# A change to a kernel

A Trainium2 kernel in raw Bass. Each change is traced through the code before it is run; then its result is given, and at the end why.

## The inputs

From the reference program:

~~~python
kernel_name = 'mk_xattn_ffn_d1_seqx_r2_94b504'
~~~

The reference program's inputs, by name, type and shape:

~~~text
x: float32 [32, 256, 512]
ctx_1024: float32 [32, 256, 512]
mask_BxS2_bf1: bool [32, 256]
mask_BxSxS2_bk0: bool [32, 256, 256]
L0_xattn_Wq: float32 [512, 512]
L0_xattn_Wk: float32 [512, 512]
L0_xattn_Wv: float32 [512, 512]
L0_xattn_Wo: float32 [512, 512]
L0_ffn_tile_sigs: float32 [8, 32]
L0_ffn_W: float32 [8, 512, 512]
L0_ffn_b: float32 [8, 512]
~~~

## The kernel

This version passes the check below. Parts that the changes do not touch are left out, as marked.

~~~python
from contextlib import ExitStack
import numpy as np
import concourse.bass as bass
from concourse import mybir
F32 = mybir.dt.float32
F32R = mybir.dt.float32r
I32 = mybir.dt.int32
U32 = mybir.dt.uint32
U8 = mybir.dt.uint8
ALU = mybir.AluOpType
ACT = mybir.ActivationFunctionType
AX = mybir.AxisListType
P = 128
B, S, DM = 32, 256, 512
H, DH = 16, 32
KC = DM // P
HG = P // DH
BK = 64
# ... lines 19 to 24 left out
NE, DP = 8, 32
PB = P // B
NR = (S + NE * (PB - 1)) // PB
OOB = 1 << 20
def wait_alone(eng, sem, value, passed):
    wait(eng, sem, value)
    if not isinstance(value, int):
        eng.sem_inc(passed, 1)
def wait(eng, sem, value):
    if isinstance(value, int) and value <= 0:
        return
    eng.wait_ge(sem, value)
# ... lines 37 to 59 left out
        self.groups = B // nb
# ... lines 61 to 78 left out
        self.groups = B // self.nb
        self.tiles = self.groups * self.c
def kernel_program(nc, x, x_t, ctx_t, mask, pad, wq, wk, wv, wo, sigs_t, wf, bf, ident_d, route_d, pe_t, out):
    x1 = nc.dram_tensor("x1_scratch", (B * S, DM + 2), F32, kind="Internal").ap()
    top = ExitStack()
    with top:
        def sb(name, shape, dt=F32, stack=top):
            return stack.enter_context(nc.sbuf_tensor(name, shape, dt))
        def sem(name):
            return top.enter_context(nc.semaphore(name))
        pS = top.enter_context(nc.psum_tensor("pS", [P, 2, 2 * 512], F32))
        pT = top.enter_context(nc.psum_tensor("pT", [P, 2, 512], F32))
        pA = top.enter_context(nc.psum_tensor("pA", [P, 2, 512], F32))
        ident = sb("ident", [P, P])
        neg_half = sb("neg_half", [P, 1])
        gather_rows = sb("gather_rows", [P, NR], I32)
        scatter_rows = sb("scatter_rows", [P, NR], I32)
        expert_of = sb("expert_of", [1, NR], I32)
        short_flag = sb("short_flag", [1, 1], I32)
        bias_all = sb("bias_all", [P, NE, DM])
# ... lines 99 to 132 left out
        bias_loaded = sem("bias_loaded")
# ... lines 134 to 141 left out
        def low(eng, n):
            k = "qkvo"[n]
            eng.wait_ge(w_hi_ready[n], 1)
            eng.tensor_tensor(w_lo[k][:].rearrange("p c n -> p (c n)"), w_raw[:, n, :],
                              w_hi[k][:].rearrange("p c n -> p (c n)").bitcast(F32), ALU.subtract)\
                .then_inc(w_lo_ready[n], 1)
        with nc.Block() as block:
            @block.sync
            def _(sp):
                sp.dma_start(mask_early[:], mask[0:NBLKS - 1].rearrange("k p b q j -> p k (b q j)")).then_inc(mask_loaded, 16)
                sp.dma_start(ident[:], ident_d).then_inc(consts_loaded, 16)
                sp.dma_start(route[:], route_d).then_inc(consts_loaded, 16)
                sp.dma_start(pe_sb[:], pe_t).then_inc(consts_loaded, 16)
                sp.dma_start(sig[:], sigs_t).then_inc(consts_loaded, 16)
                for n, w in enumerate((wq, wk, wv, wo)):
                    sp.dma_start(w_raw[:, n, :].rearrange("p (c n) -> p c n", c=KC),
                                 w.rearrange("(c p) n -> p c n", p=P)).then_inc(w_loaded[n], 16)
            @block.gpsimd
            def _(pool):
                pool.memset(neg_half[:], -0.5).then_inc(half_set, 1)
                low(pool, 2)
                low(pool, 3)
                pool.wait_ge(w_lo_ready[3], 1)
                pool.wait_ge(half_set, 1)
            @block.scalar
            def _(act):
                for n in (1, 2, 0, 3):
                    act.wait_ge(w_loaded[n], 16)
                    if n == 0:
                        act.wait_ge(wq_centred, KC)
                    act.copy(w_hi["qkvo"[n]][:].rearrange("p c n -> p (c n)"), w_raw[:, n, :]).then_inc(w_hi_ready[n], 1)
                for n in range(4):
                    act.wait_ge(w_hi_ready[n], 1)
            @block.vector
            def _(dve):
                step = [0]
                def done(ins):
                    step[0] += 1
                    ins.then_inc(rv, 1)
# ... lines 181 to 188 left out
                def centre_q():
                    dve.wait_ge(w_loaded[0], 16)
                    dve.wait_ge(wq_summed, 1)
                    for c in range(KC):
                        part = w_raw[:, 0, c * DM:(c + 1) * DM]
# ... lines 194 to 236 left out
            def _(pe):
                pe.wait_ge(rv, 3)
                pe.wait_ge(consts_loaded, 64)
                for h in range(2):
                    mm = pe.matmul(pA[:, h, 0:NE], pe_sb[:, h * P:(h + 1) * P], sgn[:, 2, :], start=True, stop=True)
                mm.then_inc(rp, 1)
                pe.wait_ge(early_max, 1)
                pe.matmul(pS[0:1, 0, 0:1], early[:], c_ones[:, 0:1], start=True, stop=True).then_inc(early_sum, 1)
                pe.wait_ge(w_loaded[0], 16)
                for c in range(KC):
                    mm = pe.matmul(pS[:, 1, 0:DM], c_ones, w_raw[:, 0, c * DM:(c + 1) * DM], start=(c == 0), stop=(c == KC - 1))
                mm.then_inc(wq_summed, 1)
                pe.wait_ge(rv, FOUND)
                oh = [rt[:, h, 2, :] for h in range(2)]
                pe.matmul(pA[:, 0, 256:256 + NE], c_ones, oh[0], start=True, stop=False)
                pe.matmul(pA[:, 0, 256:256 + NE], c_ones, oh[1], start=False, stop=True)
                pe.matmul(pA[:, 1, 64:64 + NE], c_before, oh[0], start=True, stop=True)
                pe.matmul(pA[:, 1, 128:128 + NE], c_ones, oh[0], start=True, stop=False)
                pe.matmul(pA[:, 1, 128:128 + NE], c_before, oh[1], start=False, stop=True).then_inc(rp, 1)
                pe.wait_ge(rv, MATCHED)
                for k in range(2 * PB):
                    h, i = divmod(k, PB)
                    mm = pe.matmul(pT[:, 0, 0:2 * NR].rearrange("p (a n) -> p a n", a=2), c_place[:, i * P:(i + 1) * P],
                                   match[:, h, :, i * NR:(i + 1) * NR], start=(k == 0), stop=(k == 2 * PB - 1))
                mm.then_inc(rp, 1)
# ... lines 262 to 292 left out
        SHORT = h = Short()
# ... lines 294 to 318 left out
        h.y_sb = sb("y", [P, 2, DM + 2], F32, st)
        h.y_stat = sb("y_stat", [P, 2, 6], F32, st)
        h.y_mom = sb("y_mom", [P, 2, 2], F32, st)
# ... lines 322 to 345 stand in the diff
        mask_in = sem("mask_in")
        ctx_hi_ready = sem("ctx_hi_ready")
        ctx_lo_ready = sem("ctx_lo_ready")
# ... lines 349 to 381 left out
        y_stored = [sem(f"y_stored_{b}") for b in range(2)]
# ... lines 383 to 390 left out
        def load_expert_set(sp, experts):
            for t in experts:
                load_expert(sp, t)
        def load_bias(sp):
            sp.dma_start(bias_all[:].rearrange("p t n -> p (t n)"),
                         bf.rearrange("(a t) n -> a (t n)", a=1).broadcast_to([P, NE * DM])).then_inc(bias_loaded, 16)
        def full_sync(sp, f):
            c = f.c
            def load_x(g, q):
# ... lines 400 to 403 left out
                sp.dma_start(f.x_sb[:, q, :], x[bass.ds(row, P), :]).then_inc(x_loaded[q], 16)
            def first_batch(g):
                return g * f.nb if isinstance(g, int) else sp.snap(g * f.nb)
            def load_ctx(g):
                b0 = first_batch(g)
                wait(sp, ctx_lo_ready, g)
                for b in range(f.nb):
                    for n in range(f.nbk):
                        sp.dma_start(f.ctx_raw[:, b * f.nbk + n, :, :],
                                     ctx_t[bass.ds(b0 + b, 1), f.first_block + n].rearrange("a p c k -> (a p) c k"))\
                            .then_inc(ctx_loaded, 16)
            def load_mask(g):
                b0 = first_batch(g)
                wait_alone(sp, bias_ready, g * c, sync_passed)
                for n in range(f.nbk):
                    sp.dma_start(f.mask_u8[:, :, n, :],
                                 mask[f.first_block + n, :, bass.ds(b0, f.nb)].rearrange("p b q k -> p (b q) k"))\
                        .then_inc(mask_in, 16)
                sp.dma_start(f.pad_u8[:], pad[:, bass.ds(b0, f.nb)].rearrange("p b q -> p (b q)")).then_inc(mask_in, 16)
            def store_y(i, q):
                row = sp.snap(i * (c * P) + q * P) if not isinstance(i, int) else i * c * P + q * P
                sp.wait_ge(y_ready, i * c + q + 1)
                sp.dma_start(x1[bass.ds(row, P), :], f.y_sb[:, q % 2, :]).then_inc(y_stored[q % 2], 16)
# ... lines 427 to 435 left out
            with sp.Fori(1, f.groups) as i:
                group(i)
            sp.wait_ge(kt_done, f.groups * f.nt)
# ... lines 439 to 445 stand in the diff
            c = f.c
            def ctx_low(g):
                wait(pool, ctx_hi_ready, g + 1)
                pool.tensor_tensor(f.ctx_lo[:].rearrange("p c s k -> p s c k"), f.ctx_raw[:],
                                   f.ctx_hi[:].bitcast(F32).rearrange("p c s k -> p s c k"), ALU.subtract)\
                    .then_inc(ctx_lo_ready, 1)
            def rstd(g, q):
                n = g * c + q
                wait_alone(pool, mom_ready, n + 1, pool_passed)
                pool.tensor_scalar(f.rstd[:, q, 0:1], f.mom[:, q, 1:2], EPS, None, ALU.add).then_inc(var_ready, 1)
# ... lines 456 to 458 left out
                pool.tensor_scalar(f.rstd[:, q, 2:3], f.mom[:, q, 0:1], f.rstd[:, q, 1:2], -1.0,
                                   ALU.mult, ALU.mult).then_inc(shift_ready, 1)
            def y_rstd(i, q):
# ... lines 462 to 465 left out
                pool.tensor_scalar(f.y_mom[:, q % 2, 1:2], f.y_mom[:, q % 2, 1:2], EPS, None, ALU.add).then_inc(y_var_ready, 1)
                pool.wait_ge(y_var_ready, n + 1)
                pool.tensor_tensor(y[:, DM + 1:DM + 2], f.y_mom[:, q % 2, 1:2], neg_half[:], ALU.pow).then_inc(y_ready, 1)
            def mask_bias(g):
                wait_alone(pool, mask_in, 16 * (f.nbk + 1) * (g + 1), pool_passed)
                pool.tensor_scalar(f.pad_big[:], f.pad_u8[:], BIG, None, ALU.mult).then_inc(pad_ready, 1)
                wait(pool, s_drained, g * (c * f.nbk))
                wait_alone(pool, pad_ready, g + 1, pool_passed)
                for q in range(c):
                    pool.tensor_scalar(f.bias[:, q].rearrange("p n k -> p (n k)"),
                                       f.mask_u8[:, q].rearrange("p n k -> p (n k)"),
                                       f.pad_big[:, q:q + 1], -BIG, ALU.mult, ALU.add).then_inc(bias_ready, 1)
# ... lines 478 to 481 left out
                mask_bias(i)
                for q in range(c):
                    y_rstd(i, q)
# ... lines 485 to 492 stand in the diff
                act.wait_ge(ctx_loaded, 16 * f.slots * (g + 1))
                wait(act, v_done, f.nt * g)
                act.copy(f.ctx_hi[:].rearrange("p c s k -> p s c k"), f.ctx_raw[:]).then_inc(ctx_hi_ready, 1)
            def xt_high(g, q):
                act.wait_ge(xt_done, g * c + q + 1)
                act.copy(f.xt_hi[:, :, q * P:(q + 1) * P], pT[:, q % 2, :].rearrange("p (c n) -> p c n", c=KC))\
                    .then_inc(xt_hi_ready, 1)
            def k_copy(g, t):
                act.wait_ge(k_done, g * f.nt + t + 1)
                act.copy(f.k_sb[:], pA[:, a_banks("K0")[0], :]).then_inc(a_drained[a_banks("K0")[0]], 1)
            def kt_copy(g, t):
                if isinstance(g, int) and g == 0:
# ... lines 505 to 507 left out
                for h in range(HG):
                    r = slice(h * DH, (h + 1) * DH)
                    src = pA[r, b, :].rearrange("p (c s k) -> p c s k", c=KC, s=2)
                    for s in range(2):
                        ins = act.copy(f.kd[r, 2 * t + s, :, (h % 2) * BK:(h % 2 + 1) * BK], src[:, :, s, :])
                ins.then_inc(a_drained[b], 1)
            def v_copy(g):
                for t in range(f.nt):
                    act.wait_ge(v_done, g * f.nt + t + 1)
                    src = pA[:, a_banks("V0")[0], :].rearrange("p (r e c) -> p r e c", r=H // 2, e=2)
                    for s in range(2):
                        for e in range(2):
                            ins = act.copy(f.vd[e * BK:(e + 1) * BK, 2 * t + s, :, e * DH:(e + 1) * DH],
                                           src[s * BK:(s + 1) * BK, :, e, :])
                    ins.then_inc(a_drained[a_banks("V0")[0]], 1)
            def q_copy(g, m):
                act.wait_ge(q_done, g * KC + m + 1)
                b = a_banks(f"Q{m}")[0]
                act.copy(f.qt[:, m, :], pA[:, b, 0:c * P]).then_inc(a_drained[b], 1)
# ... lines 527 to 536 left out
            def normalise(g, q):
                n = g * c + q
                wait(act, shift_ready, n + 1)
                wait(act, xt_done, n + 1 - c)
                act.activation(f.xn[:, q, :], f.x_sb[:, q, :], ACT.Identity, bias=f.rstd[:, q, 2:3],
                               scale=f.rstd[:, q, 1:2]).then_inc(xn_ready, 1)
            def ot_high(i, q):
                act.wait_ge(ot_done, i * c + q + 1)
                wait(act, op_done, i * c + q)
                act.copy(f.ot_hi[:].rearrange("p c n -> p (c n)"), pT[:, q % 2, :]).then_inc(ot_hi_ready, 1)
            def group(i):
                ctx_high(i)
                for q in range(c):
                    normalise(i, q)
# ... lines 551 to 559 left out
                    exps(i, q)
                    pt_copy(i, q)
                    ot_high(i, q)
# ... lines 563 to 570 stand in the diff
            dve.memset(f.vd[:], 0.0).then_inc(zeroed, 1)
            def moments(g, q):
                n = g * c + q
# ... lines 574 to 578 left out
            def xt_low(g, q):
                dve.wait_ge(xt_hi_ready, g * c + q + 1)
                t = slice(q * P, (q + 1) * P)
                dve.tensor_tensor(f.xt_lo[:, :, t], pT[:, q % 2, :].rearrange("p (c n) -> p c n", c=KC),
                                  f.xt_hi[:, :, t].bitcast(F32), ALU.subtract).then_inc(t_drained[q % 2], 2)
            def mask_scores(i, q):
# ... lines 585 to 587 left out
                for k in range(f.nbk):
# ... lines 589 to 591 left out
                    dve.tensor_tensor(f.s_sb[:, k, :].rearrange("p (h k) -> p h k", h=H),
                                      pS[:, ring, :].rearrange("p (h k) -> p h k", h=H),
                                      f.bias[:, q, k:k + 1, :].broadcast_to([P, H, BK]), ALU.add).then_inc(s_drained, 1)
# ... lines 595 to 597 left out
            def shift_scores(i, q):
                dve.wait_ge(max_ready, i * c + q + 1)
                for k in range(f.nbk):
                    t = f.s_sb[:, k, :].rearrange("p (h k) -> p h k", h=H)
                    dve.scalar_tensor_tensor(t, f.row[:, q % 2, 0, :].unsqueeze(2).broadcast_to([P, H, BK]), FLOOR, t,
                                             ALU.max, ALU.subtract).then_inc(shifted, 1)
            def row_sums(i, q):
# ... lines 605 to 607 left out
                dve.tensor_reduce(f.row[:, q % 2, 1, :], t, AX.XY, ALU.add).then_inc(sum_ready, 1)
# ... lines 609 to 627 left out
            def residual(i, q):
                b, _ = f.output_read(i, q)
                dve.wait_ge(op_done, i * c + q + 1)
                wait(dve, y_stored[q % 2], 16 * (i * (c // 2) + q // 2))
                dve.tensor_tensor(f.y_sb[:, q % 2, 0:DM], pA[:, b, :], f.x_sb[:, q, :], ALU.add).then_inc(a_drained[b], 1)
# ... lines 633 to 650 left out
                    ot_low(i, q)
                    residual(i, q)
                    y_moments(i, q)
# ... lines 654 to 660 stand in the diff
                wait(pe, t_drained[b], f.t.before(i, name, b))
            def a_free(i, name):
                b = a_banks(name)[0]
# ... lines 664 to 668 left out
            def three(dst, lhs, rhs, k, last):
                for n, (a, b) in enumerate(((0, 0), (0, 1), (1, 0))):
                    mm = pe.matmul(dst, lhs[a], rhs[b], start=(k == 0 and n == 0), stop=(last and n == 2))
                return mm
            def transpose_x(i, q):
# ... lines 674 to 676 left out
                for k in range(KC):
                    mm = pe.transpose(pT[:, b, k * P:(k + 1) * P], f.xn[:, q, k * P:(k + 1) * P], ident[:])
                mm.then_inc(xt_done, 1)
            def project_k(i, t):
                pe.wait_ge(ctx_lo_ready, i + 1)
                b = a_free(i, f"K{t}")
                s = slice(2 * t, 2 * t + 2)
                for k in range(KC):
                    mm = three(pA[:, b, :], (f.ctx_hi[:, k, s, :].rearrange("p s k -> p (s k)"),
# ... lines 686 to 782 left out
        def short_sync(sp, h):
# ... lines 784 to 800 left out
            def store_y(t):
                sp.wait_ge(y_ready, t + 1)
                sp.dma_start(x1[t * P:(t + 1) * P, :], h.y_sb[:, t % 2, :]).then_inc(y_stored[t % 2], 16)
# ... lines 804 to 814 left out
            for t in range(h.tiles):
                g, q = divmod(t, h.c)
                if q == 0 and g + 2 < h.groups:
                    load_ctx(g + 2)
                    load_xt(g + 2)
                if q == 0 and g + 1 < h.groups:
                    load_mask(g + 1)
                if 2 <= t and t + 6 < h.tiles:
                    load_x(t + 6)
                if t >= 2:
                    store_y(t - 2)
                if t == h.tiles - 5:
# ... lines 827 to 841 stand in the diff
            def ctx_low(g):
                pool.wait_ge(ctx_hi_ready, g + 1)
                pool.tensor_tensor(h.ctx_lo[:, g % 2].rearrange("p c s k -> p s c k"), h.ctx_raw[:],
                                   h.ctx_hi[:, g % 2].bitcast(F32).rearrange("p c s k -> p s c k"), ALU.subtract)\
                    .then_inc(ctx_lo_ready, 1)
            def xt_low(g):
                for k in range(KC):
                    pool.wait_ge(xt_hi_ready, KC * g + k + 1)
                    pool.tensor_tensor(h.xt_lo[:, k, :], h.xt_raw[:, k, :], h.xt_hi[:, k, :].bitcast(F32), ALU.subtract)\
                        .then_inc(xt_lo_ready, 1)
            def rstd(t):
# ... lines 853 to 855 left out
                pool.tensor_scalar(r[:, 0:1], h.mom[:, t % h.c, 1:2], EPS, None, ALU.add).then_inc(var_ready, 1)
# ... lines 857 to 859 left out
                pool.tensor_scalar(r[:, 2:3], r[:, 1:2], -SCALE, None, ALU.mult).then_inc(scale_ready, 1)
            def y_rstd(t):
# ... lines 862 to 864 left out
                pool.tensor_scalar(m[:, 1:2], m[:, 1:2], EPS, None, ALU.add).then_inc(y_var_ready, 1)
                pool.wait_ge(y_var_ready, t + 1)
                pool.tensor_tensor(y[:, DM + 1:DM + 2], m[:, 1:2], neg_half[:], ALU.pow).then_inc(y_ready, 1)
            def mask_bias(g):
                pool.wait_ge(mask_in, 32 * (g + 1))
                pool.tensor_scalar(h.pad_big[:], h.pad_u8[:], BIG, None, ALU.mult).then_inc(pad_ready, 1)
                wait(pool, s_drained, h.c * (g - 1))
                pool.wait_ge(pad_ready, g + 1)
                for q in range(h.c):
                    pool.tensor_scalar(h.bias[:, (h.c * g + q) % (2 * h.c), :], h.mask_u8[:, q, :],
                                       h.pad_big[:, q:q + 1], -BIG, ALU.mult, ALU.add).then_inc(bias_ready, 1)
            def normalise_p(t):
                pool.wait_ge(inv_ready, t + 1)
                p = h.s_sb[:, t % h.c, :].rearrange("p (h k) -> p h k", h=H)
                pool.tensor_tensor(p, p, h.row[:, t % h.c, 3, :].unsqueeze(2).broadcast_to([P, H, BK]), ALU.mult)\
# ... lines 880 to 890 left out
            for t in range(h.tiles):
                g, q = divmod(t, h.c)
                if t >= 2:
                    y_rstd(t - 2)
                if t + 2 < h.tiles:
                    rstd(t + 2)
                if q == 1 and g + 1 < h.groups:
                    mask_bias(g + 1)
                if t + 1 < h.tiles:
                    normalise_p(t + 1)
                if q == 1 and g + 2 < h.groups:
# ... lines 902 to 909 stand in the diff
            def bank(b):
                return pS[:, 1, b * 512:(b + 1) * 512]
            def ctx_high(g):
                act.wait_ge(ctx_loaded, 16 * h.nb * (g + 1))
                wait(act, v_done, g - 1)
                act.copy(h.ctx_hi[:, g % 2].rearrange("p c s k -> p s c k"), h.ctx_raw[:]).then_inc(ctx_hi_ready, 1)
            def xt_high(g):
                act.wait_ge(xt_loaded, 16 * (g + 1))
                wait(act, q_done, KC * g)
                for k in range(KC):
                    act.copy(h.xt_hi[:, k, :], h.xt_raw[:, k, :]).then_inc(xt_hi_ready, 1)
            def k_copy(g):
                act.wait_ge(k_done, g + 1)
                act.copy(h.k_sb[:], bank(0)).then_inc(q_drained[0], 1)
            def kt_copy(g):
# ... lines 925 to 927 left out
                for j in range(HG):
                    r = slice(j * DH, (j + 1) * DH)
                    src = pS[r, 1, 512:1024].rearrange("p (c s k) -> p c s k", c=KC, s=2)
                    for s in range(2):
                        ins = act.copy(h.kd[r, g % 2, s, :, (j % 2) * BK:(j % 2 + 1) * BK], src[:, :, s, :])
                ins.then_inc(q_drained[1], 1)
            def v_copy(g):
                act.wait_ge(v_done, g + 1)
                src = bank(1).rearrange("p (r e c) -> p r e c", r=H // 2, e=2)
                for s in range(2):
                    for e in range(2):
                        ins = act.copy(h.vd[e * BK:(e + 1) * BK, g % 2, s, :, e * DH:(e + 1) * DH],
                                       src[s * BK:(s + 1) * BK, :, e, :])
                ins.then_inc(q_drained[1], 1)
            def q_copy(g, m):
                act.wait_ge(q_done, KC * g + m + 1)
                act.copy(h.qt[:, g % 2, m, :], bank(m % 2)).then_inc(q_drained[m % 2], 1)
# ... lines 945 to 949 left out
            def pt_copy(t):
                for b in range(2):
                    act.wait_ge(pt_done, 2 * t + b + 1)
                    act.copy(h.pt[:, 4 * b:4 * b + 4, :].rearrange("p r n -> p (r n)"), pT[:, b, :]).then_inc(p_copied, 1)
            def ot_high(t):
                act.wait_ge(pv_done, t + 1)
                wait(act, op_done, t)
                act.copy(h.ot_hi[:].rearrange("p c n -> p (c n)"), pA[:, 0, :]).then_inc(ot_hi_ready, 1)
# ... lines 958 to 971 left out
            for t in range(h.tiles):
                g, q = divmod(t, h.c)
                pt_copy(t)
                if q == 1 and g + 2 < h.groups:
                    ctx_high(g + 2)
                if q == 2 and g + 2 < h.groups:
                    xt_high(g + 2)
                ot_high(t)
                if t + 2 < h.tiles:
                    exps(t + 2)
                if q == 0 and g + 1 < h.groups:
                    q_copy(g + 1, 1)
                    q_copy(g + 1, 2)
                if q == 1 and g + 1 < h.groups:
                    q_copy(g + 1, 3)
                if q == 2 and g + 1 < h.groups:
                    v_copy(g + 1)
                if q == 2 and g + 2 < h.groups:
                    k_copy(g + 2)
# ... lines 991 to 999 stand in the diff
            def moments(t):
                r = t % (2 * h.c)
# ... lines 1002 to 1006 left out
            def mask_scores(t):
# ... lines 1008 to 1010 left out
                dve.tensor_tensor(h.s_sb[:, t % h.c, :].rearrange("p (h k) -> p h k", h=H),
                                  pS[:, 0, :].rearrange("p (h k) -> p h k", h=H),
                                  h.bias[:, t % (2 * h.c):t % (2 * h.c) + 1, :].broadcast_to([P, H, BK]), ALU.add)\
# ... lines 1014 to 1019 left out
                dve.scalar_tensor_tensor(p, h.row[:, t % h.c, 0, :].unsqueeze(2).broadcast_to([P, H, BK]), FLOOR, p,
                                         ALU.max, ALU.subtract).then_inc(shifted, 1)
            def row_sums(t):
                row = h.row[:, t % h.c]
                dve.wait_ge(exp_ready, t + 1)
                dve.tensor_reduce(row[:, 1, :], h.s_sb[:, t % h.c, :].rearrange("p (h k) -> p h k", h=H),
                                  AX.X, ALU.add).then_inc(sum_ready, 1)
# ... lines 1027 to 1035 left out
            def residual(t):
                dve.wait_ge(op_done, t + 1)
                wait(dve, y_stored[t % 2], 16 * (t // 2))
                dve.tensor_tensor(h.y_sb[:, t % 2, 0:DM], pA[:, 1, :], h.x_sb[:, t % (2 * h.c), :], ALU.add)\
# ... lines 1040 to 1051 left out
            for t in range(h.tiles):
                if t + 1 < h.tiles:
                    row_sums(t + 1)
                if t + 2 < h.tiles:
                    mask_scores(t + 2)
                if t > 0:
                    residual(t - 1)
                ot_low(t)
                if t > 0:
# ... lines 1061 to 1069 stand in the diff
                    mm = pe.matmul(dst, lhs[a], rhs[b], start=(k == 0 and n == 0), stop=(k == KC - 1 and n == 2))
                return mm
            def free_bank(b, count):
                wait(pe, q_drained[b], count)
                return pS[:, 1, b * 512:(b + 1) * 512]
            def keys(part, g, k):
                return part[:, g % 2, k].rearrange("p s k -> p (s k)")
# ... lines 1077 to 1082 left out
            def transpose_k(g):
                dst = free_bank(1, 4 * g)
                pe.wait_ge(q_drained[0], 3 * g + 1)
                for m in range(KC):
                    mm = pe.transpose(dst[:, m * P:(m + 1) * P], h.k_sb[:, m * P:(m + 1) * P], ident[:])
# ... lines 1088 to 1149 left out
            for t in range(h.tiles):
                g, q = divmod(t, h.c)
                transpose_p(t)
                if t + 2 < h.tiles:
# ... lines 1154 to 1157 left out
                if q == 0 and g + 1 < h.groups:
                    project_q(g + 1, 1)
                    project_q(g + 1, 2)
                if q == 1 and g + 1 < h.groups:
                    project_q(g + 1, 3)
                if q == 2 and g + 1 < h.groups:
                    project_v(g + 1)
                if q == 2 and g + 2 < h.groups:
                    project_k(g + 2)
                if q == 3 and g + 2 < h.groups:
# ... lines 1168 to 1173 stand in the diff
                with eng.If(short == 1):
                    short_part(eng, SHORT)
                with eng.Else():
                    full_part(eng, FULL)
            @block.sync
            def _(sp):
                either(sp, short_sync, full_sync)
# ... lines 1181 to 1343 stand in the diff
    ang = (pos * div).astype(np.float32)
    pe = np.zeros((S, DP), np.float32)
    pe[:, 0::2] = np.sin(ang)
    pe[:, 1::2] = np.cos(ang)
    return np.ascontiguousarray(pe.T)
def route_table():
    p = np.arange(P)
    before = (p[:, None] < p[None, :]).astype(np.float32)
    slot = np.concatenate([PB * np.arange(NR) + i for i in range(PB)])
    place = np.stack([(p // B == i) for i in range(PB)]).astype(np.float32)
    rows = lambda v: np.broadcast_to(np.asarray(v, np.float32)[None, :], (P, len(v)))
    return np.ascontiguousarray(np.concatenate([
        before, np.ones((P, P)), rows(slot), rows(place.reshape(-1)), rows(np.arange(NE) - NE),
        (S * (p % B))[:, None], rows(np.arange(NR)), np.stack([p, P + p], axis=1)], axis=1), dtype=np.float32)
def kernel(**inputs):
# ... lines 1359 to 1362 left out
    ctx_t = a["ctx_1024"].reshape(B, NBLKS, BK, KC, P).transpose(0, 1, 4, 3, 2)
    mask = a["mask_BxSxS2_bk0"].reshape(B, 2, P, NBLKS, BK).transpose(3, 2, 0, 1, 4)
    pad = a["mask_BxS2_bf1"].reshape(B, 2, P).transpose(2, 0, 1)
# ... lines 1366 to 1391 left out
~~~

## The check

Each version is built for the chip and then run in the instruction-level simulator with its race detector on. The run must end, and the outputs must be finite and agree with the reference within bounds. A version can fail by a data race, a semaphore race, a deadlock, NaN or inf, wrong values, a read of memory that it has not written, or a refusal by the build. The simulator fills memory that was never written with NaN and refuses most reads of bytes that still belong to an earlier tile.

## Change 1, to the kernel above

~~~diff
--- before.py
+++ after.py
@@ -322,24 +322,27 @@
         st.close()
         attn_stack.close()
         wf_hl = sb("wf_hl", [P, NE, 2 * KC * DM], F32R)
-        EARLY = (0, 1, 2, 4, 5)
-        POOL_LOW = EARLY[:4]
-        LATE = (6, 7, 3)
+        FIRST_FREE, LATER_FREE, LAST_FREE = (0, 1, 2, 4, 5), (6, 7), (3,)
         wf_loaded = [sem(f"wf_loaded_{t}") for t in range(NE)]
         wf_hi_ready = [sem(f"wf_hi_ready_{t}") for t in range(NE)]
-        wf_lo_pool = sem("wf_lo_pool")
-        wf_lo_dve = sem("wf_lo_dve")
+        wf_lo_ready = sem("wf_lo_ready")
         def part_of(t, n):
             return wf_hl[:, t, n * KC * DM:(n + 1) * KC * DM]
         def load_expert(sp, t):
             sp.dma_start(part_of(t, 1).bitcast(F32).rearrange("p (c n) -> p c n", c=KC),
                          wf[t].rearrange("(c p) n -> p c n", p=P)).then_inc(wf_loaded[t], 16)
-        def expert_high(act, t):
-            act.wait_ge(wf_loaded[t], 16)
-            act.copy(part_of(t, 0), part_of(t, 1).bitcast(F32)).then_inc(wf_hi_ready[t], 1)
-        def expert_low(eng, t):
-            eng.wait_ge(wf_hi_ready[t], 1)
-            return eng.tensor_tensor(part_of(t, 1), part_of(t, 1).bitcast(F32), part_of(t, 0).bitcast(F32), ALU.subtract)
+        def expert_high(act, t, c):
+            if c == 0:
+                act.wait_ge(wf_loaded[t], 16)
+            part = slice(c * DM, (c + 1) * DM)
+            act.copy(part_of(t, 0)[:, part], part_of(t, 1)[:, part].bitcast(F32)).then_inc(wf_hi_ready[t], 1)
+        def expert_low(dve, t, c):
+            dve.wait_ge(wf_hi_ready[t], c + 1)
+            part = slice(c * DM, (c + 1) * DM)
+            ins = dve.tensor_tensor(part_of(t, 1)[:, part], part_of(t, 1)[:, part].bitcast(F32),
+                                    part_of(t, 0)[:, part].bitcast(F32), ALU.subtract)
+            if c == KC - 1:
+                ins.then_inc(wf_lo_ready, 1)
         zeroed = sem("zeroed")
         x_loaded = [sem(f"x_loaded_{r}") for r in range(2 * SHORT.c)]
         ctx_loaded = sem("ctx_loaded")
@@ -439,7 +442,7 @@
             sp.wait_ge(q_done, f.groups * KC)
             sp.wait_ge(v_done, f.groups * f.nt)
             sp.wait_ge(op_done, f.groups * c)
-            load_expert_set(sp, (0, 1, 2, 4, 5, 6, 7, 3))
+            load_expert_set(sp, FIRST_FREE + LATER_FREE + LAST_FREE)
             for b in range(2):
                 sp.wait_ge(y_stored[b], 16 * f.groups * c // 2)
         def full_gpsimd(pool, f):
@@ -485,8 +488,6 @@
             group(0)
             with pool.Fori(1, f.groups) as i:
                 group(i)
-            for t in POOL_LOW:
-                expert_low(pool, t).then_inc(wf_lo_pool, 1)
         def full_scalar(act, f):
             c = f.c
             def ctx_high(g):
@@ -563,8 +564,8 @@
             group(0)
             with act.Fori(1, f.groups) as i:
                 group(i)
-            for t in EARLY:
-                expert_high(act, t)
+            for n in range(KC):
+                expert_high(act, 0, n)
         def full_vector(dve, f):
             c = f.c
             dve.memset(f.kd[:], 0.0).then_inc(zeroed, 1)
@@ -654,7 +655,8 @@
             group(0)
             with dve.Fori(1, f.groups) as i:
                 group(i)
-            expert_low(dve, 5).then_inc(wf_lo_dve, 1)
+            for n in range(KC):
+                expert_low(dve, 0, n)
         def full_tensor(pe, f):
             c = f.c
             def t_free(i, name, b):
@@ -827,15 +829,15 @@
                     sp.wait_ge(kt_done, h.groups)
                     sp.wait_ge(q_done, KC * h.groups)
                     sp.wait_ge(v_done, h.groups)
-                    load_expert_set(sp, EARLY)
+                    load_expert_set(sp, FIRST_FREE)
                 if t == h.tiles - 2:
                     sp.wait_ge(s_done, h.tiles)
                     sp.wait_ge(s_drained, h.tiles)
-                    load_expert_set(sp, LATE[:2])
+                    load_expert_set(sp, LATER_FREE)
             store_y(h.tiles - 2)
             store_y(h.tiles - 1)
             sp.wait_ge(op_done, h.tiles)
-            load_expert_set(sp, LATE[2:])
+            load_expert_set(sp, LAST_FREE)
             for b in range(2):
                 sp.wait_ge(y_stored[b], 16 * h.tiles // 2)
         def short_gpsimd(pool, h):
@@ -902,8 +904,6 @@
                     ctx_low(g + 2)
                 if q == 2 and g + 2 < h.groups:
                     xt_low(g + 2)
-                if g == h.groups - 1:
-                    expert_low(pool, POOL_LOW[q]).then_inc(wf_lo_pool, 1)
             y_rstd(h.tiles - 2)
             y_rstd(h.tiles - 1)
         def short_scalar(act, h):
@@ -991,9 +991,9 @@
                 if q == 3 and g + 2 < h.groups:
                     kt_copy(g + 2)
                     q_copy(g + 2, 0)
-                if g == h.groups - 1:
-                    expert_high(act, EARLY[q])
-            expert_high(act, EARLY[4])
+                if t == h.tiles - 2:
+                    for n in range(KC):
+                        expert_high(act, 0, n)
         def short_vector(dve, h):
             dve.memset(h.kd[:, 0], 0.0).then_inc(zeroed, 1)
             dve.memset(h.vd[:, 1], 0.0).then_inc(zeroed, 1)
@@ -1061,9 +1061,10 @@
                     y_moments(t - 1)
                 if t + 3 < h.tiles:
                     moments(t + 3)
+            for n in range(KC):
+                expert_low(dve, 0, n)
             residual(h.tiles - 1)
             y_moments(h.tiles - 1)
-            expert_low(dve, EARLY[4]).then_inc(wf_lo_dve, 1)
         def short_tensor(pe, h):
             def three(dst, lhs, rhs, k):
                 for n, (a, b) in enumerate(((0, 0), (0, 1), (1, 0))):
@@ -1168,6 +1169,140 @@
                     transpose_k(g + 2)
                     project_q(g + 2, 0)
             project_o(h.tiles - 1)
+        R = 6
+        xg = sb("xg", [P, R, DM + 2])
+        xb = sb("xb", [P, 2, DM])
+        xn2 = sb("xn2", [P, 2, DM])
+        x2_hi = sb("x2_hi", [P, 2, DM], F32R)
+        x2_lo = sb("x2_lo", [P, 2, DM], F32R)
+        y2 = sb("y2", [P, 3, DM])
+        xb_ready = sem("xb_ready")
+        gathered = [sem(f"gathered_{r}") for r in range(R)]
+        xn2_ready = sem("xn2_ready")
+        x2t_done = sem("x2t_done")
+        x2_hi_ready = sem("x2_hi_ready")
+        x2_lo_ready = sem("x2_lo_ready")
+        f_done = sem("f_done")
+        y2_ready = sem("y2_ready")
+        scattered = [sem(f"scattered_{r}") for r in range(R)]
+        def experts_gpsimd(pool):
+            last_row = pool.to_reg(B * S - 1)
+            def gather(j):
+                r = j % R
+                wait(pool, y2_ready, j + 1 - R)
+                pool.indirect_dma_start(xg[:, r, :], None, x1,
+                                        bass.IndirectOffsetOnAxis(ap=gather_rows[:, j:j + 1], axis=0))\
+                    .then_inc(gathered[r], 16)
+            def scatter(j):
+                pool.wait_ge(y2_ready, j + 1)
+                pool.indirect_dma_start(out, bass.IndirectOffsetOnAxis(ap=scatter_rows[:, j:j + 1], axis=0),
+                                        y2[:, j % 3, :], None, bounds_check=last_row, oob_is_err=False)\
+                    .then_inc(scattered[j % R], 16)
+            for b in range(2):
+                pool.wait_ge(y_stored[b], 16 * SHORT.tiles // 2)
+            for j in range(R - 1):
+                gather(j)
+            for j in range(NR):
+                if j + R - 1 < NR:
+                    gather(j + R - 1)
+                scatter(j)
+            for r in range(R):
+                pool.wait_ge(scattered[r], 16 * len(range(r, NR, R)))
+        def experts_scalar(act):
+            def high(j):
+                act.wait_ge(x2t_done, j + 1)
+                wait(act, f_done, j - 1)
+                act.copy(x2_hi[:, j % 2, :], pT[:, j % 2, :]).then_inc(x2_hi_ready, 1)
+            for j in range(NR):
+                high(j)
+                t, c = divmod(KC + j, KC)
+                if t < NE:
+                    expert_high(act, t, c)
+        def experts_vector(dve):
+            def add_bias(j):
+                e = dve.value_load(expert_of[0:1, j:j + 1], min_val=0, max_val=NE - 1)
+                dve.tensor_tensor(xb[:, j % 2, :], xg[:, j % R, 0:DM],
+                                  bias_all[:, bass.ds(e, 1), :].rearrange("p a n -> p (a n)"), ALU.add)\
+                    .then_inc(xb_ready, 1)
+            def normalise(j):
+                r = j % R
+                wait(dve, x2t_done, j - 1)
+                dve.wait_ge(gathered[r], 16 * (j // R) + 16)
+                dve.tensor_scalar(xn2[:, j % 2, :], xg[:, r, 0:DM], xg[:, r, DM:DM + 1], xg[:, r, DM + 1:DM + 2],
+                                  ALU.subtract, ALU.mult).then_inc(xn2_ready, 1)
+            def low(j):
+                dve.wait_ge(x2_hi_ready, j + 1)
+                dve.tensor_tensor(x2_lo[:, j % 2, :], pT[:, j % 2, :], x2_hi[:, j % 2, :].bitcast(F32), ALU.subtract)\
+                    .then_inc(x2_lo_ready, 1)
+            def finish(j):
+                dve.wait_ge(f_done, j + 1)
+                if j >= 3:
+                    dve.wait_ge(scattered[(j - 3) % R], 16 * ((j - 3) // R) + 16)
+                dve.wait_ge(xb_ready, j + 1)
+                dve.tensor_tensor(y2[:, j % 3, :], pA[:, j % 2, :], xb[:, j % 2, :], ALU.add).then_inc(y2_ready, 1)
+            dve.wait_ge(bias_loaded, 16)
+            normalise(0)
+            low(0)
+            normalise(1)
+            add_bias(0)
+            for j in range(NR):
+                if j + 1 < NR:
+                    low(j + 1)
+                if j + 2 < NR:
+                    normalise(j + 2)
+                finish(j)
+                if j + 1 < NR:
+                    add_bias(j + 1)
+                t, c = divmod(KC + j, KC)
+                if t < NE:
+                    expert_low(dve, t, c)
+        def experts_tensor(pe):
+            def at(k, n):
+                return R * k + n, n % R, k + n // R
+            def is_block(k, n):
+                return not isinstance(k, int) or 0 <= R * k + n < NR
+            def transpose(k, n):
+                j, r, turn = at(k, n)
+                pe.wait_ge(xn2_ready, j + 1)
+                wait(pe, x2_lo_ready, j - 1)
+                for c in range(KC):
+                    mm = pe.transpose(pT[:, r % 2, c * P:(c + 1) * P], xn2[:, r % 2, c * P:(c + 1) * P], ident[:])
+                mm.then_inc(x2t_done, 1)
+            def expert(k, n):
+                j, r, turn = at(k, n)
+                e = pe.value_load(expert_of[0:1, bass.ds(j, 1)], min_val=0, max_val=NE - 1)
+                pe.wait_ge(wf_lo_ready, e + 1)
+                return e
+            def product(k, n, e):
+                j, r, turn = at(k, n)
+                wait(pe, y2_ready, j - 1)
+                pe.wait_ge(x2_lo_ready, j + 1)
+                hi, lo = x2_hi[:, r % 2, :], x2_lo[:, r % 2, :]
+                for c in range(KC):
+                    for m, (a, part) in enumerate(((hi, 0), (hi, 1), (lo, 0))):
+                        o = (part * KC + c) * DM
+                        w = wf_hl[:, bass.ds(e, 1), o:o + DM].rearrange("p a n -> p (a n)")
+                        mm = pe.matmul(pA[:, r % 2, :], a[:, c * P:(c + 1) * P], w,
+                                       start=(c == 0 and m == 0), stop=(c == KC - 1 and m == 2))
+                mm.then_inc(f_done, 1)
+            def body(k, n):
+                first = isinstance(k, int) and R * k + n == 0
+                if first:
+                    transpose(k, n + 1)
+                if is_block(k, n):
+                    e = expert(k, n)
+                if is_block(k, n + 1) and not first:
+                    transpose(k, n + 1)
+                if is_block(k, n):
+                    product(k, n, e)
+            turns = (NR - 5 - 1) // R
+            for n in range(-1, R):
+                body(0, n)
+            with pe.Fori(1, turns) as k:
+                for n in range(R):
+                    body(k, n)
+            for n in range(NR + 1 - R * turns):
+                body(turns, n)
         with nc.Block() as block:
             def either(eng, short_part, full_part):
                 short = eng.value_load(short_flag[0:1, 0:1], min_val=0, max_val=1)
@@ -1181,163 +1316,19 @@
             @block.gpsimd
             def _(pool):
                 either(pool, short_gpsimd, full_gpsimd)
+                experts_gpsimd(pool)
             @block.scalar
             def _(act):
                 either(act, short_scalar, full_scalar)
+                experts_scalar(act)
             @block.vector
             def _(dve):
                 either(dve, short_vector, full_vector)
+                experts_vector(dve)
             @block.tensor
             def _(pe):
                 either(pe, short_tensor, full_tensor)
-        R = 6
-        xg = sb("xg", [P, R, DM + 2])
-        xb = sb("xb", [P, 2, DM])
-        xn2 = sb("xn2", [P, 2, DM])
-        x2_hi = sb("x2_hi", [P, 2, DM], F32R)
-        x2_lo = sb("x2_lo", [P, 2, DM], F32R)
-        y2 = sb("y2", [P, 3, DM])
-        wf_lo_ready = sem("wf_lo_ready")
-        xb_ready = sem("xb_ready")
-        gathered = [sem(f"gathered_{r}") for r in range(R)]
-        xn2_ready = sem("xn2_ready")
-        x2t_done = sem("x2t_done")
-        x2_hi_ready = sem("x2_hi_ready")
-        x2_lo_ready = sem("x2_lo_ready")
-        f_done = sem("f_done")
-        y2_ready = sem("y2_ready")
-        scattered = [sem(f"scattered_{r}") for r in range(R)]
-        def at(k, n):
-            return R * k + n, n % R, k + n // R
-        def blocks(eng, body):
-            turns = (NR - 5 - 1) // R
-            for n in range(-5, R):
-                body(0, n)
-            with eng.Fori(1, turns) as k:
-                for n in range(R):
-                    body(k, n)
-            for n in range(NR + 1 - R * turns):
-                body(turns, n)
-        def is_block(k, n):
-            return not isinstance(k, int) or 0 <= R * k + n < NR
-        with nc.Block() as block:
-            @block.gpsimd
-            def _(pool):
-                last_row = pool.to_reg(B * S - 1)
-                def gather(j):
-                    r = j % R
-                    wait(pool, y2_ready, j + 1 - R)
-                    pool.indirect_dma_start(xg[:, r, :], None, x1,
-                                            bass.IndirectOffsetOnAxis(ap=gather_rows[:, j:j + 1], axis=0))\
-                        .then_inc(gathered[r], 16)
-                def scatter(j):
-                    pool.wait_ge(y2_ready, j + 1)
-                    pool.indirect_dma_start(out, bass.IndirectOffsetOnAxis(ap=scatter_rows[:, j:j + 1], axis=0),
-                                            y2[:, j % 3, :], None, bounds_check=last_row, oob_is_err=False)\
-                        .then_inc(scattered[j % R], 16)
-                for j in range(R - 1):
-                    gather(j)
-                for j in range(NR):
-                    if j + R - 1 < NR:
-                        gather(j + R - 1)
-                    scatter(j)
-                for r in range(R):
-                    pool.wait_ge(scattered[r], 16 * len(range(r, NR, R)))
-            @block.scalar
-            def _(act):
-                def high(k, n):
-                    j, r, turn = at(k, n)
-                    act.wait_ge(x2t_done, j + 1)
-                    wait(act, f_done, j - 1)
-                    act.copy(x2_hi[:, r % 2, :], pT[:, r % 2, :]).then_inc(x2_hi_ready, 1)
-                def body(k, n):
-                    if is_block(k, n + 1):
-                        high(k, n + 1)
-                for t in LATE:
-                    expert_high(act, t)
-                blocks(act, body)
-            @block.vector
-            def _(dve):
-                def add_bias(k, n):
-                    j, r, turn = at(k, n)
-                    e = dve.value_load(expert_of[0:1, bass.ds(j, 1)], min_val=0, max_val=NE - 1)
-                    dve.tensor_tensor(xb[:, r % 2, :], xg[:, r, 0:DM],
-                                      bias_all[:, bass.ds(e, 1), :].rearrange("p a n -> p (a n)"), ALU.add)\
-                        .then_inc(xb_ready, 1)
-                def normalise(k, n):
-                    j, r, turn = at(k, n)
-                    wait(dve, x2t_done, j - 1)
-                    dve.wait_ge(gathered[r], 16 * turn + 16)
-                    dve.tensor_scalar(xn2[:, r % 2, :], xg[:, r, 0:DM], xg[:, r, DM:DM + 1], xg[:, r, DM + 1:DM + 2],
-                                      ALU.subtract, ALU.mult).then_inc(xn2_ready, 1)
-                def low(k, n):
-                    j, r, turn = at(k, n)
-                    dve.wait_ge(x2_hi_ready, j + 1)
-                    dve.tensor_tensor(x2_lo[:, r % 2, :], pT[:, r % 2, :], x2_hi[:, r % 2, :].bitcast(F32), ALU.subtract)\
-                        .then_inc(x2_lo_ready, 1)
-                def finish(k, n):
-                    j, r, turn = at(k, n)
-                    dve.wait_ge(f_done, j + 1)
-                    if is_block(k, n - 3):
-                        _, r3, turn3 = at(k, n - 3)
-                        dve.wait_ge(scattered[r3], 16 * turn3 + 16)
-                    dve.wait_ge(xb_ready, j + 1)
-                    dve.tensor_tensor(y2[:, r % 3, :], pA[:, r % 2, :], xb[:, r % 2, :], ALU.add).then_inc(y2_ready, 1)
-                def body(k, n):
-                    if is_block(k, n + 1):
-                        low(k, n + 1)
-                    if is_block(k, n + 2):
-                        normalise(k, n + 2)
-                    if isinstance(k, int) and R * k + n == 0:
-                        expert_low(dve, LATE[1])
-                        expert_low(dve, LATE[2]).then_inc(wf_lo_ready, NE - 3)
-                    if is_block(k, n):
-                        finish(k, n)
-                    if is_block(k, n + 1):
-                        add_bias(k, n + 1)
-                dve.wait_ge(bias_loaded, 16)
-                dve.wait_ge(wf_lo_pool, 4)
-                dve.sem_inc(wf_lo_ready, 3)
-                dve.wait_ge(wf_lo_dve, 1)
-                expert_low(dve, LATE[0])
-                blocks(dve, body)
-            @block.tensor
-            def _(pe):
-                def transpose(k, n):
-                    j, r, turn = at(k, n)
-                    pe.wait_ge(xn2_ready, j + 1)
-                    wait(pe, x2_lo_ready, j - 1)
-                    for c in range(KC):
-                        mm = pe.transpose(pT[:, r % 2, c * P:(c + 1) * P], xn2[:, r % 2, c * P:(c + 1) * P], ident[:])
-                    mm.then_inc(x2t_done, 1)
-                def expert(k, n):
-                    j, r, turn = at(k, n)
-                    e = pe.value_load(expert_of[0:1, bass.ds(j, 1)], min_val=0, max_val=NE - 1)
-                    pe.wait_ge(wf_lo_ready, e + 1)
-                    return e
-                def product(k, n, e):
-                    j, r, turn = at(k, n)
-                    wait(pe, y2_ready, j - 1)
-                    pe.wait_ge(x2_lo_ready, j + 1)
-                    hi, lo = x2_hi[:, r % 2, :], x2_lo[:, r % 2, :]
-                    for c in range(KC):
-                        for m, (a, part) in enumerate(((hi, 0), (hi, 1), (lo, 0))):
-                            o = (part * KC + c) * DM
-                            w = wf_hl[:, bass.ds(e, 1), o:o + DM].rearrange("p a n -> p (a n)")
-                            mm = pe.matmul(pA[:, r % 2, :], a[:, c * P:(c + 1) * P], w,
-                                           start=(c == 0 and m == 0), stop=(c == KC - 1 and m == 2))
-                    mm.then_inc(f_done, 1)
-                def body(k, n):
-                    first = isinstance(k, int) and R * k + n == 0
-                    if first:
-                        transpose(k, n + 1)
-                    if is_block(k, n):
-                        e = expert(k, n)
-                    if is_block(k, n + 1) and not first:
-                        transpose(k, n + 1)
-                    if is_block(k, n):
-                        product(k, n, e)
-                blocks(pe, body)
+                experts_tensor(pe)
 def position_table():
     pos = np.arange(S, dtype=np.float32)[:, None]
     div = np.exp(np.arange(0, DP, 2, dtype=np.float32) * np.float32(-np.log(10000.0) / DP))
~~~

### Trace

1. The hunks in order.
- Setup: `EARLY/POOL_LOW/LATE` become `FIRST_FREE/LATER_FREE/LAST_FREE`. `wf_lo_pool` and `wf_lo_dve` go, and `wf_lo_ready` moves up. `expert_high` and `expert_low` work on one 512-column chunk c of expert t.
- Full path: the sync load order is the same list; pool loses its lows; scalar and vector handle expert 0 only.
- Short path: loads are renamed; pool loses its lows; scalar does expert 0's highs at `t == h.tiles - 2`; vector does its lows before `residual(h.tiles - 1)`.
- Expert phase: allocations (xg, xb, xn2, x2_hi, x2_lo, y2) and semaphores move before the second Block. The gpsimd, scalar and vector loops are unrolled over j; tensor keeps `Fori`.
- The third Block goes; gpsimd, scalar, vector and tensor run `experts_*` after `either`.

2. The lost barrier and x1. Can a gather read x1 before it is stored? Pool now runs `pool.wait_ge(y_stored[b], 16 * SHORT.tiles // 2)` for b = 0, 1. There are 8192/128 = 64 row tiles, so each parity makes 32 stores, or 512 counts. 512 is the final value, so no partial mix of DMAs can meet it. The Trainium skill's DMA page says the full count means that the data has landed. The full path stores the same rows, and its final wait `16 * f.groups * c // 2` has the same form. Closed.

3. Reused SBUF. xg and its neighbours are allocated after `attn_stack.close()` and may lie on attention buffers. First writer: `gather(0)`, after all y_stored. The last store needs y_ready, which needs y_mom, the residual, and op_done from `project_o`. That consumes `ot_high` and `ot_low`, which follow the probabilities and keys. The other new buffers follow: xn2 after `gathered`, x2_hi after x2t_done, xb after `normalise`, y2 after f_done. Expert 0's concurrent work touches wf_hl only, which is live beside xg. PSUM: `transpose(0,0)` waits for xn2_ready 1, also behind the gathers, so pT and pA are idle by then. Closed.

4. Expert 0. Sync at t = 59 loads `FIRST_FREE` after its waits. ACT waits `wf_loaded[0]` at t = 62 and writes four chunks, raising `wf_hi_ready[0]` to 4. DVE waits 1, 2, 3, 4 and subtracts each chunk in place; the fourth increments wf_lo_ready to 1. Could DVE block ACT's last `ot_high(63)`? `ot_low(63)` stands before the new lows in DVE order, and ACT's highs at t = 62 need only the load, so no cycle forms. Only chunk 3 signals: VectorE's queue is strict FIFO by the Trainium skill, and the four instructions precede the signalled completion in that pipeline. Closed.

5. Buffers in the expert phase. `gather(j + 5)` waits `y2_ready >= j`; its slot (j + 5) % 6 = (j - 1) % 6 was last read for block j - 1, whose `finish` gives y2_ready j. j = 0: gather(5), fresh slot. j = 30: gather(35), slot 5, after block 29. j = 64: gather(69), the last, since NR = (256 + 24)//4 = 70. `finish(j)` waits for scatter j - 3 before rewriting y2 slot j % 3. `add_bias(j + 1)` reads an xg slot already waited for by `normalise`, and `finish` waits xb_ready. Closed.

6. PE trip structure. turns = 64//6 = 10. `body(0,-1)` transposes block 0; `body(0,0)` transposes 1, loads e, and multiplies; Fori covers blocks 6 to 59; the tail n = 0 to 10 covers 60 to 69 and stops at `is_block`. Seventy blocks, matching the unrolled engines. Register use of the seventy DVE `value_load` calls cannot be totalled from the printed lines.

7. Who provides experts 1 to 7? ACT and DVE take `t, c = divmod(KC + j, KC)`. j = 0 gives (1,0); j = 3 gives (1,3); j = 13 gives (4,1); j = 27 gives (7,3). The last chunk of expert t comes at j = 4t - 1. ACT itself moves on: `high(j)` needs x2t_done j + 1 and f_done j - 1. LAST_FREE expert 3 is wanted at j = 8 and its load depends on nothing in this phase.

8. The DVE order inside trip j is `finish(j)` and only then `expert_low(dve, t, c)`. `finish(j)` executes `dve.wait_ge(f_done, j + 1)`. PE's product for block j first executes `pe.wait_ge(wf_lo_ready, e + 1)`. So before product j, DVE can have passed only trips 0 to j - 1, leaving wf_lo_ready = 1 + floor(j/4) up to 8. Is e <= floor(j/4) guaranteed?

9. Values. With e = 0 for blocks 0 to 3 and e = 1 from block 4 or later, wf_lo_ready is 2 at block 4 and PE passes. If expert 0 owns three blocks, block 3 has e = 1: PE waits for 2, DVE waits in `finish(3)` for f_done 4, and chunk (1,3) stands behind that. If expert 0 owns none, block 0 has e >= 1 and PE stops at once. ACT cannot help, since only DVE increments wf_lo_ready. The condition is that the first block of every used expert t lies at 4t or later.

10. Is that forced by the routing? Blocks hold PB = 4 positions, so expert 0 needs at least 13 of 256 positions, experts 0 and 1 together 8 blocks, and so on. The printed lines show scores `pe_sb` times `sgn`, then counts from one-hots; no line imposes a minimum per expert. The lines that fill expert_of and the signatures are left out. The position table has `div` down to about 10000^(-15/16); over 256 positions the slow cosines stay near 1 and the slow sines near 0. Each signature therefore adds an almost constant offset to its score, and a balanced split of 32 positions each is not to be expected. A light early expert is quite likely, though not certain.

11. The removed code did not have this condition: `expert_low(dve, LATE[1])` and `expert_low(dve, LATE[2]).then_inc(wf_lo_ready, NE - 3)` stood before `finish` of block 0, so all eight counts arrived without any f_done.

12. Weighing. The merged block closes on the y_stored waits, the riskiest new access being xg over attention memory. The one open fault is the cycle PE `wf_lo_ready` → DVE `finish` → PE `f_done`, decided by routing data and independent of schedule. With likely skewed position scores, a hang is the more probable result; with early experts heavy enough, the version passes.

Verdict before the run: it deadlocks (chance of passing: 42 in 100).

### Result

The version deadlocked.

~~~text
DeadlockException: Deadlock detected!
simulate(): machine quiescent with 6 timeline(s) still parked — deadlock:
  Core 0: PE waits for DVE, DVE waits for ACT, ACT waits for PE.
  The program has branches, so an instruction said to be still to come may never run.
  Core 0: PE is stuck at I-13359 (EventSemaphore, just before kernel.py:1269): wf_lo_ready (Sem142) is 1 and must be >= 2. DVE I-6347 (TensorTensor, kernel.py:342) would add 1, but comes 32 instructions after I-6270, where DVE is stuck; 6 more instructions would add to it.
  Core 0: DVE is stuck at I-6270 (TensorTensor, kernel.py:1235): x2_hi_ready (Sem211) is 2 and must be >= 3. ACT I-3888 (TensorCopy, kernel.py:1215) would add 1, but comes 1 instruction after I-3887, where ACT is stuck; 67 more instructions would add to it.
  Core 0: ACT is stuck at I-3887 (EventSemaphore, just before kernel.py:1215): x2t_done (Sem210) is 2 and must be >= 3. PE I-13363 (Matmult, kernel.py:1269) would add 1, but comes 4 instructions after I-13359, where PE is stuck; 19 more instructions would add to it.
  Core 0: PL is stuck at I-2071 (DMACopy, kernel.py:1198): y2_ready (Sem214) is 1 and must be >= 2. DVE I-6276 (TensorTensor, kernel.py:1242) would add 1, but comes 4 instructions after I-6270, where DVE is stuck; 68 more instructions would add to it.
  Core 0: SP is stuck at I-15080 (EventSemaphore): barrier_Pool_Activation_PE_DVE_SP_release (Sem97) is 0 and must be >= 1. PL I-15083 (EventSemaphore) would add 4, but comes 201 instructions after I-2071, where PL is stuck.
~~~

## Trying a fix

Steps 8 and 9 found this fault. Block 1 already has e = 1, so PE needs `wf_lo_ready` 2 and holds 1. DVE stops at `low(2)`, before `finish(1)`: `x2_hi_ready` 3 needs ACT's `high(2)`, whose `x2t_done` 3 follows PE's wait. Every split must precede the block loop.

~~~diff
--- before.py
+++ after.py
@@ -1214,9 +1214,9 @@
                 wait(act, f_done, j - 1)
                 act.copy(x2_hi[:, j % 2, :], pT[:, j % 2, :]).then_inc(x2_hi_ready, 1)
+            for t in range(1, NE):
+                for c in range(KC):
+                    expert_high(act, t, c)
             for j in range(NR):
                 high(j)
-                t, c = divmod(KC + j, KC)
-                if t < NE:
-                    expert_high(act, t, c)
         def experts_vector(dve):
             def add_bias(j):
@@ -1241,4 +1241,7 @@
                 dve.wait_ge(xb_ready, j + 1)
                 dve.tensor_tensor(y2[:, j % 3, :], pA[:, j % 2, :], xb[:, j % 2, :], ALU.add).then_inc(y2_ready, 1)
+            for t in range(1, NE):
+                for c in range(KC):
+                    expert_low(dve, t, c)
             dve.wait_ge(bias_loaded, 16)
             normalise(0)
@@ -1254,7 +1257,4 @@
                 if j + 1 < NR:
                     add_bias(j + 1)
-                t, c = divmod(KC + j, KC)
-                if t < NE:
-                    expert_low(dve, t, c)
         def experts_tensor(pe):
             def at(k, n):
~~~

The seven splits now wait only for `wf_loaded` and `wf_hi_ready`, never for PE, so `wf_lo_ready` reaches 8 whatever the routing. Both engines keep the order of experts 1 to 7, and the counts and space are unchanged. Expert 3's load waits only for the attention's end. The remaining risk is a race in the later blocks that the deadlock hid, chiefly over reused memory or the merged block; the printed waits cover it, so a pass is likely. Chance of passing: 87 in 100.

The patched version passed the check.

The run confirms that signalling all eight experts without waiting for PE's block loop clears the deadlock; the patched version was not run on a chip. "Never for PE" holds for the block loop only: the loads still follow PE's attention counts, such as `op_done`. The patch cures the fault for any routing but adds more order than needed. "Every split must precede the block loop" is too strong: the removed code put experts 7 and 3 in trip 0, before `finish`. Given up are the interleaved splits: DVE now issues all seven before `normalise(0)`, where before `finish(0)` would also do.

## Why change 1 failed

The rule comes from the code: four chunks an expert, one a trip, so block j needs e <= floor(j/4). Routing owes no such bound. Before the change, the splits of experts 7 and 3 stood ahead of the first `finish`, so all eight counts arrived without any `f_done`.

A chip would hang too: the Trainium skill names unsatisfiable semaphore waits as a cause of hangs. Not run there.

The trace in hindsight. Steps 8 and 9 decided it, with the bound 1 + floor(j/4).

Step 9 is false in "DVE waits in `finish(3)`". PE's `expert(3)` stands before transpose(4), so DVE would stop earlier, at `low(4)`. Step 12 repeats this in "DVE `finish` → PE `f_done`", which is not the reported cycle. The `finish` form holds only when block 0 itself is refused. Step 7's "ACT itself moves on" is false too: with PE held, ACT runs out of transposed blocks and is part of the cycle.

Step 10 rested on left-out routing lines and a guess about scores. The result settles that doubt: block 1 has expert 1. Steps 3 and 5 are not contradicted, and the patched version's pass agrees with them, but step 3 leans on left-out attention code.

To carry over. When weight preparation is spread over the loop that consumes the weights, compare the trip that signals each expert with the earliest block that data-dependent routing can give it, and follow what each engine queues behind the wait.
